# A change to a kernel

A Trainium2 kernel in raw Bass. Each change is traced through the code before it is run; then its result is given, and at the end why.

## The inputs

From the reference program:

~~~python
kernel_name = 'mk_xattn_ffn_d2_seqx_r8_94d4c2'
~~~

The reference program's inputs, by name, type and shape:

~~~text
x: float32 [4, 256, 256]
ctx_2048: float32 [4, 256, 256]
mask_BxSxS2_ff0: float32 [4, 256, 256]
L0_ffn_w_gate_up: float32 [2048, 256]
L0_ffn_w_proj: float32 [256, 1024]
L1_xattn_wq: float32 [256, 256]
L1_xattn_bq: float32 [256]
L1_xattn_wk: float32 [256, 256]
L1_xattn_bk: float32 [256]
L1_xattn_wv: float32 [256, 256]
L1_xattn_bv: float32 [256]
L1_xattn_wo: float32 [256, 256]
L1_xattn_bo: float32 [256]
L1_ffn_ln_w: float32 [256]
L1_ffn_ff_ln_w: float32 [256]
L1_ffn_wq: float32 [256, 2048]
L1_ffn_wk: float32 [256, 512]
L1_ffn_wv: float32 [256, 512]
L1_ffn_wo: float32 [2048, 256]
L1_ffn_wg: float32 [256, 16]
L1_ffn_w1: float32 [16, 256, 256]
L1_ffn_w3: float32 [16, 256, 256]
L1_ffn_w2: float32 [16, 256, 256]
~~~

## The kernel

This version passes the check below. Parts that the changes do not touch are left out, as marked.

~~~python
import concourse.bass as bass
from concourse import mybir
from contextlib import ExitStack
F32 = mybir.dt.float32
F16 = mybir.dt.float16
BF16 = mybir.dt.bfloat16
I32 = mybir.dt.int32
U16 = mybir.dt.uint16
ALU = mybir.AluOpType
ACT = mybir.ActivationFunctionType
AX = mybir.AxisListType
P = 128
B, S, D = 4, 256, 256
TOKENS = B * S
T = TOKENS // P
KB = D // P
TB = S // P
CHUNK = 512
CHUNKS = TOKENS // CHUNK
TC = CHUNK // P
LN_EPS = 1e-5
# ... lines 22 to 24 left out
INT_ROUND = 1.5 * 2.0 ** 23
ACT_EPS, W_EPS = 1e-4, 1e-6
Q8_EPS = 1e-8
# ... lines 28 to 34 left out
SLOT = 32
XG = XH * SLOT // P
XU = XG * TB
NH, NG, HD = 32, 8, 64
GH = NH // NG
AU = NG * TB
QF = NH * HD
OB = QF // P
NE = 16
TOP_K = 4
WS = 64.0
# ... lines 46 to 49 left out
EW = 3 * KB * D
HROW = 2 * D + 2 * NE
YROWS = TOKENS * TOP_K + 1 + TILES * P
GROUP_AT = (TOKENS * 2 + 1, TOKENS * 3 + 1, TOKENS, 0)
# ... lines 54 to 56 left out
IN_PLACE = (4, 5, 6)
CUT_ORDER = [e for e in range(NE) if e not in IN_PLACE] + list(IN_PLACE)
STORED = NE - len(IN_PLACE)
CUT_WITH = (3, 3, 3, 4)
# ... lines 61 to 77 stand in the diff
QRING = 4
# ... lines 79 to 95 stand in the diff
TURN_RING = 4
def build(nc, a, out):
    top = ExitStack()
    with top:
# ... lines 100 to 104 left out
        xn = sb("xn", [P, T, D], F32)
        work = sb("work", [P, T, D], F32)
        work2 = sb("work2", [P, T, D], F32)
        xt_hi = sb("xt_hi", [P, KB, TOKENS], F16)
        xt_lo = sb("xt_lo", [P, KB, TOKENS], F16)
        ct_hi = sb("ct_hi", [P, B, KB, S], F16)
        ct_lo = sb("ct_lo", [P, B, KB, S], F16)
        ident = sb("ident", [P, P], F32)
# ... lines 113 to 117 left out
        half_neg = sb("half_neg", [P, T], F32)
        stats = sb("stats", [P, T, 6], F32)
        meanvar = sb("meanvar", [P, T, 2], F32)
        shifted = sb("shifted", [P, T], F32)
        rstd = sb("rstd", [P, T], F32)
        rstd2 = sb("rstd2", [P, T], F32)
        amax = sb("amax", [P, 16], F32)
        recip = sb("recip", [P, 16], F32)
        dq = sb("dq", [P, 16], F32)
# ... lines 127 to 133 left out
        bo = sb("bo", [P, D], F32)
        neg_dup = sb("neg_dup", [P, 1], F32)
        ln_w = sb("ln_w", [P, KB], F32)
# ... lines 137 to 178 left out
        xwo_hi = xw([KB, D], F16)
        xwo_lo = xw([KB, D], F16)
# ... lines 181 to 231 left out
        ap_ = [c4([GH, S], F32) for _ in range(3)]
# ... lines 233 to 236 left out
        apt = c5([2, TB, GH * P], F32)
        ka, kb2 = ([c5([NG, 2, HD], F16), t[:, 0:2, :, :].rearrange("p b k n -> p (b k n)")
# ... lines 239 to 245 stand in the diff
        tile_ids = route[:, 64:88].bitcast(F16)[:, 0:TILES]
        first_base = route[:, 97:113]
# ... lines 248 to 261 left out
        order = c6([T * NE], F32)
# ... lines 263 to 293 left out
        ps = top.enter_context(nc.psum_tensor("ps", [P, 8, 512], F32))[:, :, :]
# ... lines 295 to 306 left out
        stat_made = sem("stat_made")
        stats_ready = sem("stats_ready")
        rstd_ready = sem("rstd_ready")
# ... lines 310 to 328 left out
        src_ready = sem("src_ready")
        blocks_transposed = sem("blocks_transposed")
        xt_hi_ready = sem("xt_hi_ready")
        xt_ready = sem("xt_ready")
# ... lines 333 to 364 left out
        x_masked = sem("x_masked")
# ... lines 366 to 373 left out
        x_normed = sem("x_normed")
        xo_out = sem("xo_out")
        xo_added = sem("xo_added")
        proj = sem("proj")
        rope_parts = sem("rope_parts")
# ... lines 379 to 382 left out
        v_ready = sem("v_ready")
# ... lines 384 to 403 left out
        e_cut_ready = sem("e_cut_ready")
        e_kept = [sem(f"e_kept{i}") for i in range(2)]
# ... lines 406 to 433 left out
        y_store = nc.dram_tensor("y_store", (YROWS, D), F32, kind="Internal").ap()
# ... lines 435 to 445 left out
        def ropes_to(n):
            return sum(m <= n for m in ROPES)
        def vals_to(n):
            return sum(m <= n for m in VALS)
# ... lines 450 to 454 left out
        def turn_target(r):
            n, half = TURNS[r][:2]
            b, c, t, _ = SIDE[n]
            rows = slice(t * P, (t + 1) * P)
# ... lines 459 to 498 left out
            return (wo_hi if hi else wo_lo)[:, o:o + OB // 2, :].rearrange("p o d -> p (o d)")
# ... lines 500 to 506 stand in the diff
                src = a[name].rearrange("e (k p) h -> e p k h", p=P)[CUT_ORDER[n]]
                sp.dma_start(dst[:, :, j, :], src).then_inc(stage_loaded[raw_buffer(n)], 16)
        HOMES = ((0, 4), (4, 7), (7, 10), (10, 13), (13, NE))
        def home_group(e):
            return [first <= e < end for first, end in HOMES].index(True)
# ... lines 512 to 515 left out
        def hidden_weights(slot, half, k):
            at = half * EW + k * 3 * D
            return w_exp[:, slot, at:at + 2 * D]
        def down_weights(slot, half, k):
            at = half * EW + k * 3 * D + 2 * D
            return w_exp[:, slot, at:at + D]
        @block.sync
        def _(sp):
# ... lines 524 to 540 left out
            sp.dma_start(bo[:, :], a["bo"].partition_broadcast(P)).then_inc(const_loaded, 16)
# ... lines 542 to 554 left out
            sp.wait_ge(src_ready, 2)
            for n in range(2):
                load_expert(sp, a, n)
# ... lines 558 to 565 stand in the diff
                sp.wait_ge(e_kept[i], 16 * len(range(i, STORED, 2)))
            def turn_by_dma(r):
                n, half, _, _, _ = TURNS[r]
                b, c, t, _ = SIDE[n]
                sp.wait_ge(tok_split, ropes_to(n))
                if r >= FIRST_TURNS + TURN_RING:
                    sp.wait_ge(*moved(r - TURN_RING))
                if c == KEY:
                    if b >= 2:
                        sp.wait_ge(a_scores, (b - 1) * AU)
                    src = (kb2 if half else ka)[t]
                else:
                    if b:
                        sp.wait_ge(a_scores, (b - 1) * AU + (2 * c - 1) * TB + t + 1)
# ... lines 580 to 582 left out
            more = STORED + 1
            for r in range(FIRST_TURNS, len(TURNS)):
                if more < NE and TURNS[r][2] > 12 * (more - STORED) + 2:
                    sp.wait_ge(e_cut_ready, more)
# ... lines 587 to 589 left out
            sp.wait_ge(proj, 12 * B)
# ... lines 591 to 599 left out
            for b in range(B):
                for i, dst in enumerate(y_back):
                    rows = y_store[GROUP_AT[i] + b * S:GROUP_AT[i] + (b + 1) * S, :]
# ... lines 603 to 605 left out
            for b in range(B):
                ts = slice(b * TB, (b + 1) * TB)
# ... lines 608 to 612 left out
        def _(pool):
            steps = 0
            def link(ins):
                nonlocal steps
                steps += 1
                ins.then_inc(pool_step, 1)
                pool.wait_ge(pool_step, steps)
# ... lines 620 to 623 left out
            def root_layernorm(n):
                pool.wait_ge(stats_ready, n + 1)
                link(nc.gpsimd.tensor_scalar(shifted[:, :], meanvar[:, :, 1], LN_EPS, 0.0, ALU.add, ALU.add))
                nc.gpsimd.tensor_tensor(rstd[:, :], shifted[:, :], half_neg[:, :], ALU.pow)\
                    .then_inc(rstd_ready, 1)
# ... lines 629 to 636 left out
            for u in range(U0):
# ... lines 638 to 647 left out
                if u == J0 + 1 or u == U0 - 1:
                    n = 0 if u < U0 - 1 else 1
                    pool.wait_ge(ms0_ready, n + 1)
                    nc.gpsimd.tensor_tensor(inv0, ms0, half_neg[:, 0:TC], ALU.pow).then_inc(inv0_ready, 1)
# ... lines 652 to 654 left out
            def cross_k_lo(b):
                for g in range(XG):
                    if g < 2:
                        pool.wait_ge(xk_y, b * 2 + g + 1)
                    else:
                        pool.wait_ge(xk_y2, b * 2 + g - 1)
# ... lines 661 to 666 stand in the diff
                parts = dst.rearrange("p (k c) -> p k c", k=KB)
                src = e_raw[raw_buffer(n)].rearrange("p (k c) -> p k c", k=KB)
                for k in range(KB):
                    nc.gpsimd.tensor_scalar(parts[:, k, 0:2 * D], src[:, k, 0:2 * D], ff_ln_w[:, k:k + 1], WS,
                                            ALU.mult, ALU.mult)
                return nc.gpsimd.tensor_scalar(parts[:, :, 2 * D:], src[:, :, 2 * D:], WS, 1.0, ALU.mult, ALU.mult)
            def cut_hi(n):
# ... lines 674 to 676 left out
                if 2 <= n < STORED:
                    pool.wait_ge(e_kept[n % 2], 16 * (n // 2))
# ... lines 679 to 681 left out
            def cut_lo(n):
                cut = cut_target(n)
                nc.gpsimd.tensor_tensor(cut[:, EW:2 * EW], e_raw[raw_buffer(n)], cut[:, 0:EW], ALU.subtract)\
                    .then_inc(e_cut_ready, 1)
            for b in range(B):
                if b:
                    pool.wait_ge(x_scores, b * XU)
                cross_k_lo(b)
# ... lines 690 to 709 stand in the diff
                b, c, t, _ = SIDE[n]
                m = ROPES.index(n)
                pool.wait_ge(tok_hi, m + 1)
                y = yb[:, m % 2, :].rearrange("p (h d) -> p h d", d=HD)
                lo, hi = (kb2[t], ka[t]) if c == KEY else (half_heads(n), half_heads(n))
                nc.gpsimd.tensor_tensor(lo[:, :, 0 if c == KEY else 1, :], y, hi[:, :, 0, :], ALU.subtract)\
                    .then_inc(tok_split, 1)
            def rope_sum(n):
                m = ROPES.index(n)
                pool.wait_ge(rope_parts, m + 1)
# ... lines 720 to 729 left out
            for i in range(UNITS + 1):
                before = [n for n in sides_at(i - 1) if n in ROPES] if i else []
                for n in before:
                    rope_sum(n)
                if i:
# ... lines 735 to 740 stand in the diff
                        cut_hi(n)
                    elif part == 1:
# ... lines 743 to 750 stand in the diff
                ts = slice(c * TC, (c + 1) * TC)
                pool.wait_ge(h_hi_made, c + 1)
                nc.gpsimd.tensor_tensor(hrow[:, ts, D:2 * D], work[:, ts, :], hrow[:, ts, 0:D], ALU.subtract)\
# ... lines 754 to 773 left out
        def _(act):
# ... lines 775 to 800 left out
            def split_hi(m, scale):
                for c in range(CHUNKS):
                    for k in range(KB):
                        act.wait_ge(blocks_transposed, 4 * m + c * KB + k + 1)
                        nc.scalar.activation(xt_hi[:, k, c * CHUNK:(c + 1) * CHUNK], ps[:, c * KB + k, :],
                                             ACT.Identity, scale=1.0 if scale is None else scale[:, k:k + 1])\
                            .then_inc(xt_hi_ready, 1)
# ... lines 808 to 844 left out
            def exponentials(b, i):
                n = b * XU + i
                act.wait_ge(x_masked, n + 1)
                if i >= 2 or not isinstance(b, int) or b:
                    act.wait_ge(x_pt_trans, n - 1)
                for h in range(4):
                    nc.scalar.activation(xp[:, i % 2, h, :], masked[:, i % 2, h, :], ACT.Exp,
                                         bias=xnm[:, i % 4, h:h + 1], scale=-1.0).then_inc(x_exp, 1)
            def cross_attend(b, more):
                def pt_second(u):
# ... lines 855 to 858 left out
                    nc.scalar.activation(xpt[:, u % 2, 1, :], ps[:, 5, :], ACT.Copy).then_inc(x_pt2, 1)
                def output(u):
                    act.wait_ge(x_o, b * XU + u + 1)
                    nc.scalar.activation(xot[:, u % TB, u // TB, :], ps[:, 6 + u % 2, 0:P], ACT.Copy)\
                        .then_inc(x_o_read, 1)
                for i in range(2, XU + 4):
                    if more and i == XU + 3:
# ... lines 866 to 868 left out
                    if more and i == XU:
                        cross_q(b + 1)
# ... lines 871 to 880 stand in the diff
            exponentials(0, 1)
# ... lines 882 to 889 stand in the diff
                    act.wait_ge(proj, n + 1)
                    nc.scalar.activation(av[b % 2][:, t, :], ps[:, SIDE_BANK[n], :], ACT.Copy, scale=1.0 / WS)\
                        .then_inc(v_ready, 1)
# ... lines 893 to 895 left out
                if c == KEY:
                    if b:
                        act.wait_ge(*source_free(turn_of(SIDE.index([g for g in SIDE if g[:3] == (b - 1, c, t)][0]))))
                        act.wait_ge(*source_free(turn_of(SIDE.index([g for g in SIDE if g[:3] == (b - 1, c, t)][0]), 1)))
# ... lines 900 to 902 left out
                else:
# ... lines 904 to 906 left out
                    nc.scalar.activation(half_heads(n)[:, :, 0, :], y, ACT.Copy).then_inc(tok_hi, 1)
            def turned_tokens(r):
                act.wait_ge(tok_transposed, r + 1)
                nc.scalar.activation(turn_target(r), heads_bank(TURNS[r][3]), ACT.Copy).then_inc(qt_act, 1)
# ... lines 911 to 936 left out
            for i in range(UNITS + 3):
                if i >= 3:
                    output_hi(i - 3)
                if 2 <= i < UNITS + 2 and i % 2:
# ... lines 941 to 952 stand in the diff
            act.wait_ge(logits_shifted, 1)
            nc.scalar.activation(expw, expw, ACT.Exp).then_inc(logits_exp, 1)
            def turned_in(i):
# ... lines 956 to 958 left out
                nc.scalar.activation(xg[:, i % 2, :, :].rearrange("p k q -> p (k q)"), ps_h[:, i % 2, 0:2 * KB * P],
                                     ACT.Copy).then_inc(xg_ready, 1)
            def turned_act(i):
# ... lines 962 to 964 left out
                nc.scalar.activation(act_t[:, i % 2, :, :].rearrange("p k q -> p (k q)"), ps_h[:, 4 + i % 2, 0:2 * KB * P],
                                     ACT.Copy).then_inc(act_t_ready, 1)
            turned_in(0)
            for i in range(TILES):
# ... lines 969 to 978 left out
                nc.scalar.activation(act_hi[:, i % 2, :], ps[:, 2 + i % 2, 0:D], ACT.Copy).then_inc(m_act_hi, 1)
            turned_act(TILES - 1)
        @block.vector
        def _(vec):
            steps = 0
            def link(ins):
                nonlocal steps
# ... lines 986 to 1000 stand in the diff
                for t in range(T):
                    last = nc.vector.tensor_scalar(xn[:, t, :], x[:, t, :], meanvar[:, t, 0:1], rstd[:, t:t + 1],
                                                   ALU.subtract, ALU.mult)
                if signal is None:
# ... lines 1005 to 1012 stand in the diff
            def q8(src, dst, rows, am, rc, d, signal):
                link(nc.vector.tensor_reduce(am[:, 0:rows], src[:, :, :], AX.X, ALU.max, apply_absolute_value=True))
                link(nc.vector.tensor_scalar(d[:, 0:rows], am[:, 0:rows], 1.0 / 127, Q8_EPS, ALU.mult, ALU.max))
                link(nc.vector.reciprocal(rc[:, 0:rows], d[:, 0:rows]))
                for r in range(rows):
                    last = nc.vector.tensor_scalar(dst[:, r, :], src[:, r, :], rc[:, r:r + 1], 127.0, ALU.mult, ALU.min)
                link(last)
                for r in range(rows):
                    last = nc.vector.tensor_scalar(dst[:, r, :], dst[:, r, :], -127.0, INT_ROUND, ALU.max, ALU.add)
                link(last)
                for r in range(rows):
                    last = nc.vector.tensor_scalar(dst[:, r, :], dst[:, r, :], INT_ROUND, d[:, r:r + 1],
                                                   ALU.subtract, ALU.mult)
                last.then_inc(signal, 1)
# ... lines 1027 to 1110 left out
            def split_lo(m, scale):
                for c in range(CHUNKS):
                    for k in range(KB):
                        vec.wait_ge(xt_hi_ready, 4 * m + c * KB + k + 1)
                        cols = slice(c * CHUNK, (c + 1) * CHUNK)
                        nc.vector.scalar_tensor_tensor(
                            xt_lo[:, k, cols], ps[:, c * KB + k, :],
                            1.0 if scale is None else scale[:, k:k + 1], xt_hi[:, k, cols],
                            ALU.mult, ALU.subtract).then_inc(xt_ready, 1)
# ... lines 1120 to 1209 left out
            def mask_and_max(b, i):
# ... lines 1211 to 1217 left out
                for h in range(4):
                    last = nc.vector.tensor_tensor_reduce(
# ... lines 1220 to 1229 stand in the diff
                        cross_q_halves(b + 1)
                    if more and i == XU + 1:
                        mask_and_max(b + 1, 0)
                    u = i - 2
                    n = b * XU + u
                    vec.wait_ge(x_pt_trans, n + 1)
# ... lines 1236 to 1244 stand in the diff
                    nc.vector.reciprocal(xrec[:, t, :].unsqueeze(2), o[:, :, XD:XD + 1]).then_inc(x_rec, 1)
                    vec.wait_ge(x_rec, b * TB + t + 1)
                    nc.vector.tensor_tensor(work[:, b * TB + t, :].rearrange("p (h d) -> p h d", d=XD), o[:, :, 0:XD],
                                            xrec[:, t, :].unsqueeze(2).broadcast_to([P, XH, XD]), ALU.mult)\
                        .then_inc(x_normed, 1)
# ... lines 1250 to 1254 left out
            mask_and_max(0, 1)
            for b in range(B - 1):
# ... lines 1257 to 1280 stand in the diff
                vec.wait_ge(proj, n + 1)
                if m >= 2:
                    vec.wait_ge(tok_split, m - 1)
                hv = "p (h d) -> p h d"
                src = ps[:, SIDE_BANK[n], :].rearrange(hv, d=HD)
                y, r = yb[:, m % 2, :].rearrange(hv, d=HD), yr[:, m % 2, :].rearrange(hv, d=HD)
                half = HD // 2
                nc.vector.tensor_tensor(y, src, cos[:, t, :].unsqueeze(1).broadcast_to([P, 8, HD]), ALU.mult)
                nc.vector.tensor_tensor(r[:, :, 0:half], src[:, :, half:HD],
                                        sin[:, t, 0:half].unsqueeze(1).broadcast_to([P, 8, half]), ALU.mult)
                nc.vector.tensor_tensor(r[:, :, half:HD], src[:, :, 0:half],
                                        sin[:, t, half:HD].unsqueeze(1).broadcast_to([P, 8, half]), ALU.mult)\
                    .then_inc(rope_parts, 1)
            def rope_whole(n):
                rope(n)
                m = ROPES.index(n)
                vec.wait_ge(rope_parts, m + 1)
# ... lines 1298 to 1320 left out
            def add_attention(b):
                vec.wait_ge(wo_out, (b + 1) * AU)
                for t in range(TB):
                    nc.vector.scalar_tensor_tensor(xn[:, b * TB + t, :], ps[:, 6, t * D:(t + 1) * D], 1.0 / WS,
                                                   xn[:, b * TB + t, :], ALU.mult, ALU.add).then_inc(x4_added, 1)
# ... lines 1326 to 1334 left out
            for i in range(UNITS + 3):
# ... lines 1336 to 1340 left out
                    output_lo(i - 3)
                if i < UNITS:
# ... lines 1343 to 1357 stand in the diff
            nc.vector.memset(beyond[:, :, 0:1], 1.0)
            link(nc.vector.memset(all_ones, 1.0))
# ... lines 1360 to 1364 left out
            link(nc.vector.tensor_scalar(logits, ps[:, 4, 0:T * NE], 1.0 / WS, None, ALU.mult))
# ... lines 1366 to 1470 left out
            for b in range(B):
                ts = slice(b * TB, (b + 1) * TB)
# ... lines 1473 to 1479 left out
        def _(pe):
# ... lines 1481 to 1499 left out
            for t in range(T):
                if t >= 4:
                    pe.wait_ge(fp8_scaled, t - 3)
                for k in range(KB):
                    last = mm(ps[:, (t % 4) * 2 + k, 0:D], q_t[:, k, t * P:(t + 1) * P],
# ... lines 1505 to 1511 stand in the diff
                            last = nc.tensor.transpose(ps[:, c * KB + k, t * P:(t + 1) * P],
                                                       src[:, c * TC + t, k * P:(k + 1) * P], ident[:, :])
                        last.then_inc(blocks_transposed, 1)
            pe.wait_ge(fp8_scaled, T)
            transpose_tokens(0, xn)
            pe.wait_ge(w0_ready, 2)
            pe.wait_ge(xt_ready, 4)
# ... lines 1519 to 1573 left out
            def products(dst, pairs):
                n = 0
                for (ah, al), (bh, bl) in pairs:
                    for l, r in ((ah, bh), (ah, bl), (al, bh)):
                        last = mm(dst, l, r, start=(n == 0), stop=(n == 3 * len(pairs) - 1))
                        n += 1
                return last
# ... lines 1581 to 1596 left out
            def project_v(b):
                for t in range(TB):
                    rows = slice(t * P, (t + 1) * P)
# ... lines 1600 to 1602 left out
            def scores(b, u):
# ... lines 1604 to 1613 left out
                for h in range(4):
                    rows = slice(h * SLOT, (h + 1) * SLOT)
# ... lines 1616 to 1645 left out
            def cross_attend(b, more):
                for i in range(2, XU + 3):
                    if i < XU:
                        scores(b, i)
                    if more and i == XU:
                        pe.wait_ge(x_masked, (b + 1) * XU)
                        project_q(b + 1)
# ... lines 1653 to 1658 stand in the diff
                        values(b, i - 3)
                if more:
                    pe.wait_ge(x_o_read, (b + 1) * XU - 1)
                    project_v(b + 1)
                pe.wait_ge(x_o_read, (b + 1) * XU)
                for t in range(TB):
# ... lines 1665 to 1670 stand in the diff
            project_v(0)
            scores(0, 1)
# ... lines 1673 to 1698 stand in the diff
                    w = [(wq_hi[:, k, (c - 1) * 512:c * 512], wq_lo[:, k, (c - 1) * 512:c * 512]) for k in range(KB)]
                rows = slice((b * TB + t) * P, (b * TB + t + 1) * P)
                products(ps[:, SIDE_BANK[n], :], [((xt_hi[:, k, rows], xt_lo[:, k, rows]), w[k]) for k in range(KB)])\
                    .then_inc(proj, 1)
            def turn_tokens(r):
                n, half, _, bank, _ = TURNS[r]
                b, c, t, _ = SIDE[n]
                pe.wait_ge(tok_split, ropes_to(n))
                past = [q for q in range(r) if TURNS[q][3] == bank]
                if past:
                    pe.wait_ge(*read_out(past[-1]))
# ... lines 1710 to 1716 left out
            def a_score(u):
                b, g, t = u // AU, u % AU // TB, u % TB
                L = (t + 1) * P
                if u < 2:
                    pe.wait_ge(v_ready, 2)
# ... lines 1722 to 1735 left out
            def a_turn(u):
# ... lines 1737 to 1740 left out
                if t:
                    if u > 1:
                        pe.wait_ge(a_pt2, u // 2)
                    past = [r for r in range(FIRST_TURNS) if TURNS[r][3] == 4]
# ... lines 1745 to 1767 left out
            def out_projection(u):
# ... lines 1769 to 1772 left out
                for o in range(2):
                    hi, lo = ot_hi[:, u % 4, o, :], ot_lo[:, u % 4, o, :]
                    for l, r in ((hi, wo_hi), (hi, wo_lo), (lo, wo_hi)):
                        first = u % AU == 0 and o == 0 and l is hi and r is wo_hi
# ... lines 1777 to 1784 left out
            for i in range(UNITS + 3):
                if 2 <= i < UNITS + 2:
                    a_turn(i - 2)
                if i < UNITS:
# ... lines 1789 to 1801 stand in the diff
                                [((xt_hi[:, k, rows], xt_lo[:, k, rows]), (wg_hi[:, k, :], wg_lo[:, k, :]))
                                 for k in range(KB)])
# ... lines 1804 to 1849 left out
            def turn_act(i):
# ... lines 1851 to 1853 left out
                for half, src in enumerate((act_hi, act_lo)):
                    for k in range(KB):
                        at = (half * KB + k) * P
# ... lines 1857 to 1943 left out
~~~

## The check

Each version is built for the chip and then run in the instruction-level simulator with its race detector on. The run must end, and the outputs must be finite and agree with the reference within bounds. A version can fail by a data race, a semaphore race, a deadlock, NaN or inf, wrong values, a read of memory that it has not written, or a refusal by the build. The simulator fills memory that was never written with NaN and refuses most reads of bytes that still belong to an earlier tile.

## Change 1, to the kernel above

~~~diff
--- before.py
+++ after.py
@@ -61,17 +61,19 @@
 UNITS = B * AU
 KEY, VAL = 0, 5
 def in_place_order():
-    first = [(KEY, 0), (KEY, 1), (1, 0), (1, 1), (VAL, 0), (VAL, 1), (2, 0), (2, 1)]
-    order = [(0, c, t, -1) for c, t in first]
-    own = [(3, 0), (3, 1), (4, 0), (4, 1)]
-    following = [(KEY, 0), (KEY, 1), (VAL, 0), (VAL, 1), (1, 0), (1, 1), (2, 0), (2, 1)]
-    at = [0, 1, 2, 4, 5, 6, 8, 9, 10, 12, 13, 14]
+    order = [(0, c, t, -1) for c, t in ((KEY, 0), (KEY, 1), (1, 0), (1, 1), (VAL, 0), (VAL, 1))]
+    own = {0: (2, 0), 1: (2, 1), 3: (3, 0), 4: (3, 1), 6: (4, 0), 7: (4, 1)}
+    following = {10: (KEY, 0), 11: (1, 0), 12: (KEY, 1), 13: (1, 1), 14: (VAL, 0), 15: (VAL, 1)}
     for b in range(B):
-        groups = [(b, c, t) for c, t in own] + [(b + 1, c, t) for c, t in following if b + 1 < B]
-        order += [g + (b * AU + u,) for g, u in zip(groups, at)]
+        for u in range(AU):
+            if u in own:
+                order.append((b,) + own[u] + (b * AU + u,))
+            elif u in following and b + 1 < B:
+                order.append((b + 1,) + following[u] + (b * AU + u,))
     return order
 SIDE = in_place_order()
-SIDE_BANK = [(7, 6, 5, 2, 1, 0, 7, 6)[n] if n < 8 else 7 for n in range(len(SIDE))]
+SIDE_BANK = [(7, 6, 5, 2, 1, 0)[n] if n < 6 else 7 for n in range(len(SIDE))]
+TURN_O, OUT_O, TURN_H = 2, 5, 8
 ROPES = [n for n, g in enumerate(SIDE) if g[1] != VAL]
 VALS = [n for n, g in enumerate(SIDE) if g[1] == VAL]
 QS = [n for n, g in enumerate(SIDE) if g[1] not in (KEY, VAL)]
@@ -79,17 +81,10 @@
 def turns_in_order():
     order = [(0, 0, -1, 4, "act"), (0, 1, -1, 3, "vec"), (1, 0, -1, 4, "act"), (1, 1, -1, 3, "vec"),
              (2, 0, -1, 4, "act"), (3, 0, -1, 3, "vec")]
-    at = {(3, 0): 2, (3, 1): 3, (4, 0): 5, (4, 1): 7, (1, 0): 13, (1, 1): 14, (2, 0): 15, (2, 1): 17}
-    keys = {(0, 0): 8, (0, 1): 9, (1, 0): 10, (1, 1): 11}
     later = []
-    for n, (b, c, t, _) in enumerate(SIDE):
-        if n < 4 or c == VAL:
-            continue
-        if c == KEY:
-            later += [(n, h, (b - 1) * AU + keys[t, h]) for h in range(2)]
-        else:
-            later.append((n, 0, t if n < 8 else (b - 1 if c < 3 else b) * AU + at[c, t]))
-    later.sort(key=lambda r: r[2])
+    for n, (b, c, t, u) in enumerate(SIDE):
+        if n >= 4 and c != VAL:
+            later += [(n, h, u + 2) for h in range(2 if c == KEY else 1)]
     return order + [(n, h, u, None, "dma") for n, h, u in later]
 TURNS = turns_in_order()
 FIRST_TURNS = sum(r[2] < 0 for r in TURNS)
@@ -239,7 +234,7 @@
                     .rearrange("p (g m d) -> p g m d", m=2, d=HD)] for t in (ct_hi, ct_lo))
         anm, asum, arec = (tiny[:, i * 16:(i + 1) * 16].rearrange("p (u h) -> p u h", u=4) for i in range(3))
         av = [carver(37888, 38912)([TB, NG * HD], F32), c5([TB, NG * HD], F32)]
-        e_raw = [t[:, 0:EW // D, :].rearrange("p t d -> p (t d)") for t in (xn, work2)]
+        e_raw = [t[:, 0:EW // D, :].rearrange("p t d -> p (t d)") for t in (work2, xn)]
         e_cut = [carver(11264 + i * EW, 11264 + i * EW + EW)([2 * EW], F16) for i in range(2)]
         w_exp = carver(SLOT0, ARENA)([NE, 2 * EW], F16)
         slot_ids = route[:, 0:64].bitcast(F16)
@@ -500,7 +495,13 @@
         def stage_wait(eng, i):
             eng.wait_ge(stage_loaded[i % 2], 16 * sum(FW_DMAS[i % 2:i + 1:2]))
         def raw_buffer(n):
-            return n % 2 if n < STORED else 1
+            return n % 2 if n < STORED else 0
+        def batch_tiles(b):
+            return slice(b * TB, (b + 1) * TB)
+        def batch_tokens(b):
+            return slice(b * S, (b + 1) * S)
+        def mid_bank(b, first):
+            return 7 if b else first
         def load_expert(sp, a, n):
             dst = e_raw[raw_buffer(n)].rearrange("p (k w h) -> p k w h", k=KB, w=3)
             for j, name in enumerate(("w1", "w3", "w2")):
@@ -558,8 +559,9 @@
             for n in range(STORED):
                 sp.wait_ge(e_cut_ready, n + 1)
                 sp.dma_start(e_store[CUT_ORDER[n]], e_cut[n % 2]).then_inc(e_kept[n % 2], 16)
-                if n + 2 <= STORED:
+                if n + 2 < STORED:
                     load_expert(sp, a, n + 2)
+            load_expert(sp, a, STORED)
             def expert_home(e):
                 sp.dma_start(w_exp[:, expert_slot(e), :], e_store[e]).then_inc(fetched[home_group(e)], 16)
             for i in range(2):
@@ -661,6 +663,15 @@
                     nc.gpsimd.tensor_tensor(kl[:, g, :], ky[:, g, :], kh[:, g, :], ALU.subtract).then_inc(xk_ready, 1)
             pool.wait_ge(xw_loaded, 80)
             nc.gpsimd.tensor_scalar(mask, mask, -1.0, 1.0, ALU.mult, ALU.mult).then_inc(mask_negated, 1)
+            def root_mid(b):
+                ts = batch_tiles(b)
+                pool.wait_ge(stats_ready, 3 + b + 1)
+                link(nc.gpsimd.tensor_scalar(shifted[:, ts], meanvar[:, ts, 1], LN_EPS, 0.0, ALU.add, ALU.add))
+                link(nc.gpsimd.tensor_tensor(rstd[:, ts], shifted[:, ts], half_neg[:, ts], ALU.pow))
+                link(nc.gpsimd.tensor_tensor(shifted[:, ts], rstd[:, ts], rstd[:, ts], ALU.mult))
+                link(nc.gpsimd.tensor_tensor(shifted[:, ts], shifted[:, ts], meanvar[:, ts, 1], ALU.mult))
+                link(nc.gpsimd.tensor_scalar(shifted[:, ts], shifted[:, ts], LN_EPS, 0.0, ALU.add, ALU.add))
+                nc.gpsimd.tensor_tensor(rstd2[:, ts], shifted[:, ts], half_neg[:, ts], ALU.pow).then_inc(rstd_ready, 1)
             def cut_target(n):
                 return e_cut[n % 2] if n < STORED else w_exp[:, expert_slot(CUT_ORDER[n]), :]
             def scaled_weights(n, dst):
@@ -690,20 +701,16 @@
                 for n in range(sum(CUT_WITH[:b]), sum(CUT_WITH[:b + 1])):
                     cut_hi(n)
                     cut_scaled(n)
+                    if n == STORED - 1:
+                        root_mid(0)
                     cut_lo(n)
-            root_layernorm(3)
-            def root_rms(n):
-                pool.wait_ge(stats_ready, n)
+            def root_rms():
+                pool.wait_ge(stats_ready, 3 + B + 1)
                 link(nc.gpsimd.tensor_tensor(shifted[:, :], meanvar[:, :, 0], meanvar[:, :, 0], ALU.mult))
                 link(nc.gpsimd.tensor_tensor(shifted[:, :], shifted[:, :], meanvar[:, :, 1], ALU.add))
                 link(nc.gpsimd.tensor_scalar(shifted[:, :], shifted[:, :], LN_EPS, 0.0, ALU.add, ALU.add))
                 nc.gpsimd.tensor_tensor(rstd2[:, :], shifted[:, :], half_neg[:, :], ALU.pow)\
                     .then_inc(rstd_ready, 1)
-            pool.wait_ge(rstd_ready, 4)
-            link(nc.gpsimd.tensor_tensor(shifted[:, :], rstd[:, :], rstd[:, :], ALU.mult))
-            link(nc.gpsimd.tensor_tensor(shifted[:, :], shifted[:, :], meanvar[:, :, 1], ALU.mult))
-            link(nc.gpsimd.tensor_scalar(shifted[:, :], shifted[:, :], LN_EPS, 0.0, ALU.add, ALU.add))
-            nc.gpsimd.tensor_tensor(rstd2[:, :], shifted[:, :], half_neg[:, :], ALU.pow).then_inc(rstd_ready, 1)
             for t in range(TB):
                 nc.gpsimd.memset(kb2[t][:, :, 1, :], 0.0).then_inc(kb_zeroed, 1)
             def token_lo(n):
@@ -735,6 +742,8 @@
                     normalise(i - 1)
                 for n in before:
                     token_lo(n)
+                if i % AU == OUT_O + 1 and i // AU + 1 < B:
+                    root_mid(i // AU + 1)
                 if i % 4 == 0 and 0 < i // 4 <= 3 * len(IN_PLACE):
                     n, part = STORED + (i // 4 - 1) // 3, (i // 4 - 1) % 3
                     if part == 0:
@@ -743,8 +752,8 @@
                         cut_scaled(n)
                     else:
                         cut_lo(n)
-            root_rms(5)
-            pool.wait_ge(src_ready, 5)
+            root_rms()
+            pool.wait_ge(src_ready, 2 + 2 * B + 1)
             nc.gpsimd.iota(trash_ids, pattern=[[P, TILES]], base=2 * TOKENS + 1, channel_multiplier=1)\
                 .then_inc(trash_made, 1)
             for c in range(2):
@@ -871,10 +880,23 @@
                         cross_k(b + 1)
                     if i < XU + 2:
                         pt_second(i - 2)
+                    if not more and i == XU:
+                        turned_o_hi(0)
                     if i < XU:
                         exponentials(b, i)
                 if more:
                     exponentials(b + 1, 1)
+            def turned_o_hi(b):
+                act.wait_ge(blocks_transposed, 8 + 2 * b + 1)
+                nc.scalar.activation(xt_hi[:, :, batch_tokens(b)],
+                                     ps[:, mid_bank(b, 0), :].rearrange("p (k q) -> p k q", k=KB), ACT.Copy)\
+                    .then_inc(xt_hi_ready, 1)
+            def turned_h_hi(b):
+                act.wait_ge(blocks_transposed, 8 + 2 * b + 2)
+                for k in range(KB):
+                    last = nc.scalar.activation(xt_hi[:, k, batch_tokens(b)], ps[:, mid_bank(b, 3), k * S:(k + 1) * S],
+                                                ACT.Identity, scale=ln_w[:, k:k + 1])
+                last.then_inc(xt_hi_ready, 1)
             cross_q(0)
             cross_k(0)
             exponentials(0, 0)
@@ -882,8 +904,7 @@
             with act.Fori(0, B - 1) as b:
                 cross_attend(b, True)
             cross_attend(B - 1, False)
-            split_hi(2, None)
-            split_hi(3, ln_w)
+            turned_h_hi(0)
             def token_hi(n):
                 b, c, t, _ = SIDE[n]
                 if c == VAL:
@@ -941,12 +962,19 @@
                     pt_second(i - 2)
                 for n in sides_at(i - 1) if i else []:
                     token_hi(n)
+                if i % AU == TURN_O + 1 and i // AU + 1 < B:
+                    turned_o_hi(i // AU + 1)
+                if i % AU == TURN_H + 1 and i // AU + 1 < B:
+                    turned_h_hi(i // AU + 1)
+                if i == 0:
+                    for k in range(2):
+                        act.wait_ge(e_kept[k], 16 * len(range(k, STORED, 2)))
                 if i < UNITS:
                     exponentials(i)
             def row_hi(c):
                 ts = slice(c * TC, (c + 1) * TC)
                 nc.scalar.activation(hrow[:, ts, 0:D], work[:, ts, :], ACT.Copy).then_inc(h_hi_made, 1)
-            act.wait_ge(src_ready, 5)
+            act.wait_ge(src_ready, 2 + 2 * B + 1)
             row_hi(0)
             split_hi(4, ff_ln_w)
             row_hi(1)
@@ -986,15 +1014,18 @@
                 steps += 1
                 ins.then_inc(vec_step, 1)
                 vec.wait_ge(vec_step, steps)
+            stats_begun = 0
             def stat(t, src):
+                nonlocal stats_begun
+                stats_begun += 1
                 nc.vector.bn_stats(stats[:, t, :], src[:, t, :]).then_inc(stat_made, 1)
-            def aggregate(n):
-                vec.wait_ge(stat_made, (n + 1) * T)
-                for t in range(T):
+            def aggregate(tiles=range(T)):
+                vec.wait_ge(stat_made, stats_begun)
+                for t in tiles:
                     last = nc.vector.bn_aggr(meanvar[:, t, :], stats[:, t, :])
                 last.then_inc(stats_ready, 1)
             def layernorm(n, signal=None, meanwhile=None):
-                aggregate(n)
+                aggregate()
                 if meanwhile:
                     meanwhile()
                 vec.wait_ge(rstd_ready, n + 1)
@@ -1005,8 +1036,8 @@
                     link(last)
                 else:
                     last.then_inc(signal, 1)
-            def rms_scale(n):
-                vec.wait_ge(rstd_ready, n + 1)
+            def rms_scale():
+                vec.wait_ge(rstd_ready, 3 + B + 1)
                 for t in range(T):
                     last = nc.vector.tensor_scalar(work[:, t, :], xn[:, t, :], rstd2[:, t:t + 1], None, ALU.mult)
                 last.then_inc(src_ready, 1)
@@ -1220,10 +1251,67 @@
                         masked[:, i % 2, h, :], ps[:, h, 0:S], mask[:, b, i % 2, :],
                         1.0, 3.4e38, ALU.add, ALU.min, xnm[:, i % 4, h:h + 1])
                 last.then_inc(x_masked, 1)
+            def o_scale(b):
+                ts = batch_tiles(b)
+                link(nc.vector.tensor_reduce(amax[:, ts], work[:, ts, :], AX.X, ALU.max, apply_absolute_value=True))
+                link(nc.vector.tensor_scalar(dq[:, ts], amax[:, ts], 1.0 / 127, Q8_EPS, ALU.mult, ALU.max))
+                link(nc.vector.reciprocal(recip[:, ts], dq[:, ts]))
+            def o_quantise(b):
+                tiles = range(b * TB, (b + 1) * TB)
+                for t in tiles:
+                    last = nc.vector.tensor_scalar(work[:, t, :], work[:, t, :], recip[:, t:t + 1], 127.0, ALU.mult, ALU.min)
+                link(last)
+                for t in tiles:
+                    last = nc.vector.tensor_scalar(work[:, t, :], work[:, t, :], -127.0, INT_ROUND, ALU.max, ALU.add)
+                link(last)
+                for t in tiles:
+                    last = nc.vector.tensor_scalar(work[:, t, :], work[:, t, :], INT_ROUND, dq[:, t:t + 1],
+                                                   ALU.subtract, ALU.mult)
+                last.then_inc(src_ready, 1)
+                ts = batch_tiles(b)
+                link(nc.vector.tensor_tensor(x[:, ts, :], x[:, ts, :], bo[:, :].unsqueeze(1).broadcast_to([P, TB, D]),
+                                             ALU.add))
+            def turned_o_lo(b):
+                vec.wait_ge(xt_hi_ready, 8 + 2 * b + 1)
+                nc.vector.tensor_tensor(xt_lo[:, :, batch_tokens(b)],
+                                        ps[:, mid_bank(b, 0), :].rearrange("p (k q) -> p k q", k=KB),
+                                        xt_hi[:, :, batch_tokens(b)], ALU.subtract).then_inc(xt_ready, 1)
+            def add_cross(b):
+                vec.wait_ge(xo_out, (b + 1) * TB)
+                for t in range(TB):
+                    row = b * TB + t
+                    nc.vector.scalar_tensor_tensor(x[:, row, :], ps[:, mid_bank(b, 1), t * D:(t + 1) * D], 1.0 / WS,
+                                                   x[:, row, :], ALU.mult, ALU.add).then_inc(xo_added, 1)
+                for t in range(TB):
+                    row = b * TB + t
+                    vec.wait_ge(xo_added, row + 1)
+                    stat(row, x)
+                aggregate(range(b * TB, (b + 1) * TB))
+            def normal_rows(b):
+                vec.wait_ge(rstd_ready, 3 + b + 1)
+                tiles = range(b * TB, (b + 1) * TB)
+                for t in tiles:
+                    last = nc.vector.tensor_scalar(xn[:, t, :], x[:, t, :], meanvar[:, t, 0:1], rstd[:, t:t + 1],
+                                                   ALU.subtract, ALU.mult)
+                link(last)
+                for t in tiles:
+                    last = nc.vector.tensor_scalar(work[:, t, :], xn[:, t, :], rstd2[:, t:t + 1], None, ALU.mult)
+                last.then_inc(src_ready, 1)
+            def turned_h_lo(b):
+                vec.wait_ge(xt_hi_ready, 8 + 2 * b + 2)
+                for k in range(KB):
+                    last = nc.vector.scalar_tensor_tensor(xt_lo[:, k, batch_tokens(b)],
+                                                          ps[:, mid_bank(b, 3), k * S:(k + 1) * S], ln_w[:, k:k + 1],
+                                                          xt_hi[:, k, batch_tokens(b)], ALU.mult, ALU.subtract)
+                last.then_inc(xt_ready, 1)
             def cross_attend(b, more):
                 for i in range(2, XU + 2):
                     if i < XU:
                         mask_and_max(b, i)
+                    if more and b == B - 2 and i == XU:
+                        vec.wait_ge(x_normed, TB + 1)
+                        o_scale(0)
+                        o_quantise(0)
                     if more and i == XU:
                         cross_q(b + 1)
                         cross_k(b + 1)
@@ -1236,9 +1324,13 @@
                     if u >= 2:
                         vec.wait_ge(x_o, n - 1)
                     nc.vector.tensor_copy(xpt[:, u % 2, 0, :], ps[:, 4, :]).then_inc(x_pt, 1)
+                    if not more and i == XU:
+                        turned_o_lo(0)
                 if more:
                     mask_and_max(b + 1, 1)
                     cross_v(b + 1)
+                else:
+                    add_cross(0)
                 for t in range(TB):
                     vec.wait_ge(x_turned_back, b * TB + t + 1)
                     o = ps[:, 4 + t, :].rearrange("p (h d) -> p h d", d=SLOT)
@@ -1257,24 +1349,9 @@
                 cross_attend(b, True)
             cross_attend(B - 1, False)
             vec.wait_ge(x_normed, T + 1)
-            q8(work, work, T, amax, recip, dq, src_ready)
-            link(nc.vector.tensor_tensor(x[:, :, :], x[:, :, :], bo[:, :].unsqueeze(1).broadcast_to([P, T, D]), ALU.add))
-            split_lo(2, None)
-            for t in range(T):
-                vec.wait_ge(xo_out, t + 1)
-                nc.vector.scalar_tensor_tensor(x[:, t, :], ps[:, 4 + t % 4, 0:D], 1.0 / WS, x[:, t, :],
-                                               ALU.mult, ALU.add).then_inc(xo_added, 1)
-                if t:
-                    vec.wait_ge(xo_added, t)
-                    stat(t - 1, x)
-            vec.wait_ge(xo_added, T)
-            stat(T - 1, x)
-            vec.wait_ge(e_cut_ready, STORED)
-            for i in range(2):
-                vec.wait_ge(e_kept[i], 16 * len(range(i, STORED, 2)))
-            layernorm(3)
-            rms_scale(4)
-            split_lo(3, ln_w)
+            vec.wait_ge(e_cut_ready, STORED - 1)
+            normal_rows(0)
+            turned_h_lo(0)
             def rope(n):
                 b, c, t, _ = SIDE[n]
                 m = ROPES.index(n)
@@ -1343,15 +1420,29 @@
                     score_max(i)
                 if i > AU and i % AU == 3:
                     add_attention(i // AU - 1)
+                if i % AU == TURN_O + 1 and i // AU + 1 < B:
+                    turned_o_lo(i // AU + 1)
                 for n in sides_at(i):
                     if n in ROPES:
                         rope(n)
+                if i // AU + 1 < B:
+                    nb, at = i // AU + 1, i % AU
+                    if at == 0:
+                        o_scale(nb)
+                    elif at == 1:
+                        o_quantise(nb)
+                    elif at == OUT_O:
+                        add_cross(nb)
+                    elif at == OUT_O + 2:
+                        normal_rows(nb)
+                    elif at == TURN_H + 1:
+                        turned_h_lo(nb)
                 if i == UNITS:
                     nc.vector.tensor_tensor(x[:, 0:T - TB, :], x[:, 0:T - TB, :], xn[:, 0:T - TB, :], ALU.add)
             add_attention(B - 1)
             vec.wait_ge(x4_added, T)
-            aggregate(4)
-            rms_scale(5)
+            aggregate()
+            rms_scale()
             nc.vector.tensor_tensor(x[:, T - TB:T, :], x[:, T - TB:T, :], xn[:, T - TB:T, :], ALU.add)
             split_lo(4, ff_ln_w)
             nc.vector.memset(sel[:, T * NE:], 0.0)
@@ -1505,7 +1596,7 @@
                               cq[:, t // TB, k, :], start=True, stop=True)
                 last.then_inc(fp8_product, 1)
             def transpose_tokens(m, src):
-                pe.wait_ge(src_ready, m + 1)
+                pe.wait_ge(src_ready, m + 1 if m < 2 else 2 + 2 * B + 1)
                 for c in range(CHUNKS):
                     for k in range(KB):
                         for t in range(TC):
@@ -1653,6 +1744,11 @@
                         project_k(b + 1)
                     if more and i > XU:
                         scores(b + 1, i - XU - 1)
+                    if not more and i == XU:
+                        pe.wait_ge(x_masked, B * XU)
+                        turn_mid(0, 0, 0)
+                    if not more and i == XU + 2:
+                        project_o(0)
                     if i < XU + 2:
                         turn(b, i - 2)
                     if i >= 3:
@@ -1665,6 +1761,21 @@
                     for g in range(XG):
                         last = nc.tensor.transpose(ps[:, 4 + t, g * P:(g + 1) * P], xot[:, t, g, :], ident[:, :])
                     last.then_inc(x_turned_back, 1)
+            def turn_mid(b, step, bank):
+                pe.wait_ge(src_ready, 2 + 2 * b + step + 1)
+                for k in range(KB):
+                    for t in range(TB):
+                        at = k * S + t * P
+                        last = nc.tensor.transpose(ps[:, bank, at:at + P], work[:, b * TB + t, k * P:(k + 1) * P],
+                                                   ident[:, :])
+                last.then_inc(blocks_transposed, 1)
+            def project_o(b):
+                pe.wait_ge(xt_ready, 8 + 2 * b + 1)
+                for t in range(TB):
+                    rows = slice((b * TB + t) * P, (b * TB + t + 1) * P)
+                    products(ps[:, mid_bank(b, 1), t * D:(t + 1) * D],
+                             [((xt_hi[:, k, rows], xt_lo[:, k, rows]), (xwo_hi[:, k, :], xwo_lo[:, k, :]))
+                              for k in range(KB)]).then_inc(xo_out, 1)
             project_q(0)
             project_k(0)
             scores(0, 0)
@@ -1673,26 +1784,30 @@
             with pe.Fori(0, B - 1) as b:
                 cross_attend(b, True)
             cross_attend(B - 1, False)
-            transpose_tokens(2, work)
-            pe.wait_ge(xt_ready, 12)
-            for t in range(T):
-                rows = slice(t * P, (t + 1) * P)
-                if t >= 4:
-                    pe.wait_ge(xo_added, t - 3)
-                products(ps[:, 4 + t % 4, 0:D],
-                         [((xt_hi[:, k, rows], xt_lo[:, k, rows]), (xwo_hi[:, k, :], xwo_lo[:, k, :]))
-                          for k in range(KB)]).then_inc(xo_out, 1)
-            pe.wait_ge(xo_added, T)
-            transpose_tokens(3, work)
-            pe.wait_ge(xt_ready, 16)
+            turn_mid(0, 1, mid_bank(0, 3))
+            pe.wait_ge(xt_ready, 8 + 2)
             pe.wait_ge(fw_ready, FW)
+            def side_bank_free(u):
+                past = max((m for m in range(len(SIDE)) if SIDE_BANK[m] == 7 and SIDE[m][3] < u),
+                           key=lambda m: SIDE[m][3])
+                nb = u // AU + 1
+                mids = [(u // AU * AU + at, w) for at, w in ((TURN_O, (xt_ready, 8 + 2 * nb + 1)),
+                                                            (OUT_O, (xo_added, (nb + 1) * TB)),
+                                                            (TURN_H, (xt_ready, 8 + 2 * nb + 2)))
+                        if nb < B and SIDE[past][3] < u // AU * AU + at < u]
+                if mids:
+                    pe.wait_ge(*mids[-1][1])
+                elif SIDE[past][1] == VAL:
+                    pe.wait_ge(v_ready, vals_to(past))
+                else:
+                    pe.wait_ge(rope_parts, ropes_to(past))
             def project(n):
                 b, c, t, _ = SIDE[n]
-                past = [m for m in range(n) if SIDE_BANK[m] == SIDE_BANK[n]]
-                if past and SIDE[past[-1]][1] == VAL:
-                    pe.wait_ge(v_ready, vals_to(past[-1]))
-                elif past:
-                    pe.wait_ge(rope_parts, ropes_to(past[-1]))
+                u = SIDE[n][3]
+                if u >= 0:
+                    side_bank_free(u)
+                    if u % AU > TURN_H and b:
+                        pe.wait_ge(xt_ready, 8 + 2 * b + 2)
                 if c in (KEY, VAL):
                     w = [(wkv_hi[:, c // 5, k, :], wkv_lo[:, c // 5, k, :]) for k in range(KB)]
                 else:
@@ -1789,13 +1904,23 @@
                     a_score(i)
                 for n in sides_at(i):
                     project(n)
+                if i // AU + 1 < B:
+                    nb, at = i // AU + 1, i % AU
+                    if at in (TURN_O, OUT_O, TURN_H):
+                        side_bank_free(i)
+                    if at == TURN_O:
+                        turn_mid(nb, 0, 7)
+                    elif at == OUT_O:
+                        project_o(nb)
+                    elif at == TURN_H:
+                        turn_mid(nb, 1, 7)
                 if 2 <= i < UNITS + 2:
                     a_values(i - 2)
                 if i >= 3:
                     out_projection(i - 3)
             pe.wait_ge(x4_added, T)
             transpose_tokens(4, work)
-            pe.wait_ge(xt_ready, 20)
+            pe.wait_ge(xt_ready, 8 + 2 * B + 4)
             for t in range(T):
                 rows = slice(t * P, (t + 1) * P)
                 last = products(ps[:, 4, t * NE:(t + 1) * NE],
~~~

### Trace

1. Hunks in order.
- `in_place_order`, `SIDE_BANK`, `TURN_O, OUT_O, TURN_H = 2, 5, 8`: first sides cut from eight to six; later sides all use bank 7.
- `turns_in_order`: DMA turns at unit u+2.
- `e_raw` becomes (work2, xn); `raw_buffer(n)` is 0 from STORED on; helpers added.
- SP: load 13 moves after the store loop.
- Pool: `root_mid(b)`; `root_rms` waits `stats_ready` 8; `src_ready` waits become 11.
- ACT: `turned_o_hi`, `turned_h_hi`; the `e_kept` wait moves here.
- Vector: counted `stat_made`, per-batch o quantise, cross add, norm.
- PE: `turn_mid`, `project_o`, `side_bank_free`; final `xt_ready` wait 20.

2. Constants: T=8, TB=2, AU=16, UNITS=64. `d=SLOT` over 512 columns gives 16 heads, so XU=8. STORED=13, EW=1536.

3. Semaphore totals.
- `blocks_transposed`: 8, then 2 per batch, gives 16. `split_hi(4)` waits 4*4+1=17 onward, which agrees.
- `xt_hi_ready` also reaches 16, and `split_lo(4)` starts at 17.
- `xt_ready` ends at 16+4=20, equal to `8 + 2 * B + 4`.
- `src_ready`: 2, then 2 per batch = 10, then `rms_scale` makes 11.
- `stats_ready`/`rstd_ready`: 3, then 4..7, then 8.
- `stat_made`: 24+8+8=40, if the unseen calls go through `stat`.
All fit.

4. Could the raw-buffer swap overwrite something? Load n+2 goes out after `e_cut_ready` n+1. At n=10 load 12 goes to work2. Expert 11 sits in xn and is consumed at `e_cut_ready` 12. `normal_rows(0)` writes xn tiles 0 and 1 after `vec.wait_ge(e_cut_ready, STORED - 1)`, which is 12. Load 13 into work2 follows `e_cut_ready` 13, so expert 12 has been read. The load count in `cut_hi` (674 to 676) is left out.

5. Is there a cycle around `root_mid(0)`? Pool stands before `cut_lo(12)` and waits `stats_ready` 4. Vector raises it in `add_cross(0)`, which needs `xo_out` 2, hence `project_o(0)`, hence `xt_ready` 9. That needs ACT `turned_o_hi(0)`, PE `turn_mid(0,0,0)` and `src_ready` 3, raised by `o_quantise(0)` at b=2. None of them needs Pool beyond `cross_k_lo(3)`, issued before batch 3's cuts. Vector then needs `e_cut_ready` 12, from `cut_lo(11)`, already issued. No cycle.

6. `if more and b == B - 2` needs an integer b. Vector's loop is `for b in range(B - 1)`, so the test is a build-time one. The tests added for ACT and PE, under `Fori`, are only of `not more` and i. `vec.wait_ge(x_normed, TB + 1)` matches the one extra increment implied by the old `T + 1`, whose source is left out.

7. Last cross pass, banks. PE at i=8 waits `x_masked` 32, so every masked read of banks 0 to 3 is finished. Transposes fill bank 0 at columns 0, 128, 256, 384. ACT reads, then Vector reads after `xt_hi_ready` 9, so the two readers do not collide. At i=10 `project_o(0)` writes bank 1. ACT at i=8 does `pt_second(6)` first, needing PE `turn(b, 6)`, which PE issues after `turn_mid`; `turn_mid` does not need ACT i=8. It proceeds.

8. xt WAR: `turned_o_hi(0)` overwrites tokens 0..255, last read by `project_q(0)`. PE transposes come later in PE order, and ACT waits on them. `turned_h_hi(b)` follows `project_o(b)` on PE the same way.

9. The first six projections now have no bank wait; are banks 7,6,5,2,1,0 free? `pe.wait_ge(xt_ready, 8 + 2)` follows Vector's reads of banks 0, 1, 3, 4 and 5. Banks 6 and 7 were released by `x_o_read`. Bank 2 had its masked reads.

10. Bank 7 in batch 0. u=0: past is n=0, `rope_parts` 1. u=2: past u=1, rope wait. u=3: mid at 2, waits `xt_ready` 11, from Vector i=3, where `turned_o_lo` precedes `rope`. ACT i=3 needs `output_hi(0)`, whose values PE issued at i=2. u=5: past u=4. u=6: mid at 5, waits `xo_added` 4, from Vector i=5. u=8: rope of u=7. u=10: mid at 8, waits `xt_ready` 12, from Vector i=9. u=16: past u=15 is VAL, waits `v_ready`. Middle trip i=18: `turn_mid(2,0,7)` waits `src_ready` 7, from Vector i=17; `add_attention(0)` at Vector i=19 needs `wo_out` 16, issued by PE at i=18. Batch 3 has no mids, and `nb < B` drops them.

11. Pool i=6 runs `root_mid(1)` after Vector i=5; Vector i=7 runs `normal_rows(1)`, and PE i=8 turns it. Pool by then needs unit 5's exponentials. `normal_rows` rewrites work after `xo_out` was waited, so PE's o transposes are finished.

12. SP order: turns are sorted by u+2. `more`=14 waits `e_cut_ready` 14 before a turn above 14; Pool gives it at i=12, and that turn (b=1, c=1, t=1) serves unit 17. `more`=15 waits before turns above 26, with the cut at i=24. The c=2 turns at 2 and 3 precede units 4 and 5; c=3 at 5, 6 precedes 8; c=4 at 8, 9 precedes 12.

13. Rope ring of two: from unit 1 on, the rope at unit i waits for m-2, which lies at i-2 or earlier, split by Pool at i-1 or earlier. Good.

14. Removed waits. Vector lost `e_kept`; ACT takes it at i=0 before `exponentials(0)`. `e_cut` spans 2*EW=3072 words, and the three `ap_` tiles take 3*4*256=3072 words, which suggests that `ap_` is the overlap. Offsets (in 181 to 231) are left out. Pool's zeroing of `kb2` touches ct_lo batches 0 and 1; `stats_ready` 4 comes after PE's work on them.

15. `xwo_hi`/`xwo_lo` now live until `project_o(3)` at i=37, beside self-attention buffers and the in-place cuts that start at i=4. An overlap would corrupt them, yet the carver ranges are left out, so no fault can be asserted.

16. PSUM groups: `project_o` finishes t=0 before the start of t=1 clears the bank's bits; the Trainium skill's PSUM page says that such a start clears bits, not data. Vector waits for both. Operands are legal: Pool touches SBUF only, and ACT and Vector read PSUM.

17. Weighing: no printed line fails. The riskiest access is the new reading of `xwo_*` during self-attention, whose placement is unseen; the riskiest printed one is bank 7 shared by sides and mids, closed by `pe.wait_ge(*mids[-1][1])`. The forecast is a pass.

Verdict before the run: it passes the check (chance of passing: 73 in 100).

### Result

The version passed the check.

## Why change 1 passed

A near version deadlocked:

~~~text
DeadlockException: Deadlock detected!
simulate(): machine quiescent with 30 timeline(s) still parked — deadlock:
  core 0 I-164: parked on SemWait { wait: SyncWait { sync_type: semaphore, id: 186, ant_name: Some("tok_split"), wait_mode: sem_ge_imm, wait_value: Some(7), wait_reg: None }, receive_overhead_ns: 0 }
  core 0 I-1887: parked on SemWait { wait: SyncWait { sync_type: semaphore, id: 202, ant_name: Some("a_o"), wait_mode: sem_ge_imm, wait_value: Some(2), wait_reg: None }, receive_overhead_ns: 8 }
[cut]
~~~

From that version to this one:

~~~diff
--- before.py
+++ after.py
@@ -1421,4 +1421,6 @@
                 if i > AU and i % AU == 3:
                     add_attention(i // AU - 1)
+                if i % AU == TURN_O + 1 and i // AU + 1 < B:
+                    turned_o_lo(i // AU + 1)
                 for n in sides_at(i):
                     if n in ROPES:
@@ -1430,6 +1432,4 @@
                     elif at == 1:
                         o_quantise(nb)
-                    elif at == TURN_O + 1:
-                        turned_o_lo(nb)
                     elif at == OUT_O:
                         add_cross(nb)
~~~

The easiest place to break is Vector's unit 3. PE puts `turn_mid(1, 0, 7)` into bank 7 at i=2. At i=3 it must project side 8, (0, 3, 0, 3), into the same bank. There `side_bank_free(3)` finds past u=1 and the mid at 2, so PE waits `xt_ready` 8 + 2*1 + 1 = 11. Only Vector's `turned_o_lo(1)` gives that value, also at i=3. In the passing version it stands before `for n in sides_at(i):`, so it runs first, then PE projects, then `rope(8)` gets its `proj`.

The near version had the call in the `elif at == TURN_O + 1:` branch, after the ropes. Vector waited in `rope(8)` for a projection, while PE waited for the `xt_ready` that Vector would raise afterwards. The message fits: `ropes_to(8)` counts sides 0, 1, 2, 3, 6, 7, 8, which is 7, the parked `tok_split` value. `a_o` 2 likely belongs to unit 1's values, which PE issues at i=3 after `project`. The PE and Vector waits themselves are cut from the message.

The other mids escape: `add_cross` at 5 and `turned_h_lo` at 9 share no unit with a rope. The deciding rule, that each engine issues its waits in program order, comes from the code and the message.

The trace in hindsight. The forecast was right. Step 10 decided it: it took `xt_ready` 11 at u=3 and closed it with "`turned_o_lo` precedes `rope`", exactly the order that the near version lacked. Steps 11 and 12 recount correctly, as do the totals in step 3. Steps 3, 4, 14 and 15 rest partly on left-out lines: the unseen `stat` calls, the load count in `cut_hi`, the `ap_` offsets and the placement of `xwo_hi` and `xwo_lo`. The overlap of `ap_` with `e_cut` was a guess from equal sizes. The pass settles those doubts for the simulator only; a chip run is not run.

To carry over. When work is interleaved through one shared PSUM bank, check within each unit that the engine freeing the bank issues that release before its own wait on the bank's next product. Do it for every unit where a release and a consumer of the next product fall together, here unit 3 of each batch that has a following one.
